# A change to a kernel

A Trainium2 kernel in raw Bass. Each change is traced through the code before it is run; then its result is given, and at the end why.

## The inputs

From the reference program:

~~~python
kernel_name = 'mk_xattn_ffn_d1_seqx_r8_42ee46'
~~~

The reference program's inputs, by name, type and shape:

~~~text
x: float32 [16, 100, 256]
ctx_2048: float32 [16, 1444, 256]
L0_xattn_Wq: float32 [256, 256]
L0_xattn_bq: float32 [256]
L0_xattn_Wkv: float32 [256, 512]
L0_xattn_bkv: float32 [512]
L0_xattn_Wp: float32 [256, 256]
L0_xattn_bp: float32 [256]
L0_ffn_Wr: float32 [256, 8]
L0_ffn_br: float32 [8]
L0_ffn_W1: float32 [256, 1024]
L0_ffn_b1: float32 [1024]
L0_ffn_W2: float32 [1024, 256]
L0_ffn_b2: float32 [256]
L0_ffn_A1: float32 [8, 16, 256]
L0_ffn_B1: float32 [8, 1024, 16]
L0_ffn_A2: float32 [8, 16, 1024]
L0_ffn_B2: float32 [8, 256, 16]
~~~

## The kernel

This version passes the check below. Parts that the changes do not touch are left out, as marked.

~~~python
from contextlib import ExitStack
import concourse.bass as bass
import numpy as np
from concourse import mybir
F32 = mybir.dt.float32
BF16 = mybir.dt.bfloat16
F16 = mybir.dt.float16
ALU = mybir.AluOpType
ACT = mybir.ActivationFunctionType
AX = mybir.AxisListType
RMAX = bass.bass_isa.ReduceOp.max
ds = bass.ds
P = 128
BATCH, SEQ, D = 16, 100, 256
H, HD = 16, 16
NQ = BATCH * SEQ
NK = 16 * 1444
E, R, FF = 8, 16, 1024
DC = D // P
FC = FF // P
LORA_SCALE = 2.0
EPS = 1e-5
QMAX = 127.0
PMAX = 255.0
SMIN = 1e-8
RNE = 12582912.0
INT_STEP = 2.0 ** -24
QT_TILES = 13
NQP = QT_TILES * P
XTILES = 16
TPS = 4
STEP = TPS * P
Q_STEPS = XTILES // TPS
K_STEPS = NK // STEP
STEPS = Q_STEPS + K_STEPS + 1
RING = 3
LOOP_AT = Q_STEPS + 1
LOOP_N = (STEPS - 1 - RING - LOOP_AT) // RING
BODIES = 12
CHUNKS = 2 * BODIES
CSTEP = 962
CSIZE = NK - (CHUNKS - 1) * CSTEP
CHALF = CSIZE // 2
JOBS = 2 * QT_TILES
BLOCKS, BODY_C = 4, 3
QB = NQ // BLOCKS
GROUPS, GT = 15, 4
BTILES = GROUPS * GT
TILES = BODY_C * BTILES + 1
LASTK = NK - P
DUP = BODY_C * BTILES * P - LASTK
YR = 5
LAG_SUM, LAG_PV = 2, 3
SINGLE = (2, 6, 10, 14)
JOBS_AT = [1 if s in SINGLE else 2 for s in range(GROUPS)]
REGION = BTILES * P
REGIONS = [(0, REGION), (REGION, REGION), (2 * REGION, NK - 2 * REGION)]
KROWS = ((0, 0), (16, 0), (32, 0), (48, 1), (64, 1), (80, 2))
QROWS = ((0, 0), (16, 1), (32, 2), (48, 0), (64, 1), (80, 0))
NROW = 6 * HD
MROW = NROW + 3
VCH = 20
VPARTS = GROUPS // 5
SLOTS_BLOCK = BODY_C * JOBS + 2
SLOTS_HEAD = BLOCKS * SLOTS_BLOCK + 2
assert sum(JOBS_AT) == JOBS and CSIZE % 2 == 0 and DUP == 64
assert Q_STEPS + 1 + RING * LOOP_N <= STEPS - 2
EPI_SLOT = 6
ITEMS = FC * E
BATCH_I = 8
AR, CR = 4, 16
R_STEPS = 8 + 2 * 9 + 1
class Step:
    def __init__(self, first, i=None):
        self.first, self.i = first, i
        self.n = first if i is None else first + RING * i
        self.r = first % RING
    def uses(self, since):
        u = (self.first - since) // RING + 1
        return u if self.i is None else u + self.i
    def __add__(self, k):
        return Step(self.first + k, self.i)
def prep_slots(eng, slot):
    for k in range(-1, LOOP_AT):
        slot(Step(k))
    with eng.Fori(0, LOOP_N) as i:
        for s in range(RING):
            slot(Step(LOOP_AT + s, i))
    for k in range(LOOP_AT + RING * LOOP_N, STEPS + 1):
        slot(Step(k))
def has(k, first=0):
    return k.i is not None or first <= k.first < STEPS
def build(nc, x, ctx, Wq, bq, Wkv, bkv, Wp, bp, Wr, br, W1, b1, W2, b2, A1, B1, A2, B2, out):
    stack = ExitStack()
    with stack:
        def sem(name):
            return stack.enter_context(nc.semaphore(name))
        def dram(name, shape, dt):
            return nc.dram_tensor(name, shape, dt, kind="Internal").ap()
        def tensors(st):
            return lambda name, shape, dt: st.enter_context(nc.sbuf_tensor(name, shape, dt))
        kT_d = dram("kT_parts", (3, D, NK), BF16)
        qT_d = dram("qT_parts", (3, D, XTILES * P), BF16)
        v32_d = dram("v_float", (TILES * P, D), F32)
        v_d = dram("v_int", (H * 9, P, VCH * HD), F16)
        vx_d = dram("v_int_last", (H, P, HD), F16)
        x_rows, ctx_rows = x.rearrange("b s d -> (b s) d"), ctx.rearrange("b s d -> (b s) d")
        psum = stack.enter_context(nc.psum_tensor("psum", [P, 8, 512], F32))
        sb = tensors(stack)
        identf = sb("identf", [P, P], F32)
        identb = sb("identb", [P, P], BF16)
        ones = sb("ones", [P, 1], F32)
        ones_x = sb("ones_x", [P, 1], F32)
        sel = sb("sel", [P, HD + 1], F32)
        vabs = sb("vabs", [P, D], F32)
        vscale = sb("vscale", [P, D], F32)
        vinv = sb("vinv", [P, D], F32)
        vmax = sb("vmax", [P, D], F32)
        O = sb("O", [SEQ, BLOCKS * H + 1, BLOCKS, HD], F32)
        with ExitStack() as st:
            sb = tensors(st)
            src = sb("src", [P, RING, TPS, D], F32)
            srcT = sb("srcT", [P, RING, DC, STEP], F32)
            kv = sb("kv", [P, RING, TPS, 2 * D], F32)
            kq = sb("kq", [P, RING, TPS * H, HD], F32)
            kscale = sb("kscale", [P, RING, TPS * H], F32)
# ... lines 127 to 135 left out
            xsq = sb("xsq", [P, QT_TILES, D], F32)
            stat = sb("stat", [P, 3, QT_TILES], F32)
        with ExitStack() as st:
            sb = tensors(st)
            K3 = sb("K3", [P, 2, NK], BF16)
            QT = sb("QT", [P, 3, NQP], BF16)
            mpart = sb("mpart", [P, QT_TILES, CHUNKS], F32)
            mx = sb("mx", [P, 3, QT_TILES], F32)
            m3 = sb("m3", [P, 3, QT_TILES], BF16)
            mT = sb("mT", [3 * QT_TILES, P], BF16)
            vwin = sb("vwin", [P, VPARTS, VCH, HD], F16)
            vxw = sb("vxw", [P, HD], F16)
            pv_s = sb("pv_s", [P, QB], F32)
# ... lines 149 to 210 left out
        src_turned, src_copied = sem("src_turned"), sem("src_copied")
        projected, biased = sem("projected"), sem("biased")
        abs_done, scale_done, inv_done, scaled, rounded_k, kprime = (
            sem("abs_done"), sem("scale_done"), sem("inv_done"), sem("scaled"), sem("rounded_k"), sem("kprime"))
        k_turned, part0, rest0, part1, part2 = sem("k_turned"), sem("part0"), sem("rest0"), sem("part1"), sem("part2")
        v_step_max, v_max = sem("v_step_max"), sem("v_max")
        k_stored = [sem(f"k_stored{r}") for r in range(RING)]
        v_stored = [sem(f"v_stored{r}") for r in range(RING)]
        v_absmax, v_scaled = sem("v_absmax"), sem("v_scaled")
        vin_in, vin_scaled, vo_ready, vo_stored = sem("vin_in"), sem("vin_scaled"), sem("vo_ready"), sem("vo_stored")
        vx_in, vx_scaled, vx_round, vx_zero, vx_stored = sem("vx_in"), sem("vx_scaled"), sem("vx_round"), sem("vx_zero"), sem("vx_stored")
        k_in = [sem(f"k_in{r}") for r in range(3)]
        q_in, m_in = sem("q_in"), sem("m_in")
        v_in = [sem(f"v_in{q}") for q in range(VPARTS)]
        vxw_in = sem("vxw_in")
        main_init, ones_ready, ring_init = sem("main_init"), sem("ones_ready"), sem("ring_init")
        s1_ready, s1_free = sem("s1_ready"), sem("s1_free")
        m_step, m3_ready, mt_copied = sem("m_step"), sem("m3_ready"), sem("mt_copied")
# ... lines 229 to 244 left out
        def wait_prep_stores(eng):
            for r in range(RING):
                last = Step(STEPS - 1 - (STEPS - 1 - r) % RING)
                eng.wait_ge(k_stored[r], 48 * last.uses(r))
                eng.wait_ge(v_stored[r], 16 * last.uses(Q_STEPS + (r - Q_STEPS) % RING))
        def kv_psum(j):
            return psum[:, 2 + j, :]
        ct_psum, kt_psum = psum[:, 0:2, :], psum[:, 6:8, :]
        def s1_buf(n):
            return psum[:, 2 * (n % 2):2 * (n % 2) + 2, :]
        def s2_bank(j):
            return psum[:, 4 + j % 2, 0:QB]
        PV, SUM = psum[:, 6, 0:QB], psum[:, 7, 0:QB]
        def block_of(h, b):
            return BLOCKS * h + b
        def groups_before(h, b, c):
            return BODY_C * GROUPS * block_of(h, b) + GROUPS * c
        def tiles_before(h, b, c):
            return TILES * block_of(h, b) + 1 + BTILES * c
        def body_of(h, b, c):
            return BODIES * h + BODY_C * b + c
        PRO_SLOTS = BODIES * JOBS + 2
        def s1_at(h, b, c, pass1):
            if pass1:
                return PRO_SLOTS + SLOTS_HEAD * h + SLOTS_BLOCK * b + JOBS * c
            return PRO_SLOTS + SLOTS_HEAD * (H - 1) + 2 * b
        def bodies(eng, body, head_start=lambda h, pass1: None):
            with eng.Fori(0, H - 1) as h:
                head_start(h, True)
                with eng.Fori(0, BLOCKS) as b:
                    body(h, b, 0, True)
                    with eng.Fori(1, BODY_C) as c:
                        body(h, b, c, True, later=True)
                body(h, None, None, True)
            head_start(H - 1, False)
            with eng.Fori(0, BLOCKS) as b:
                body(H - 1, b, 0, False)
                with eng.Fori(1, BODY_C) as c:
                    body(H - 1, b, c, False, later=True)
        FW = 16 * (10 + E + E * DC)
        T2 = psum[:, 4:6, 0:QB]
        def item(i):
            pair, e, f2 = i // (2 * E), i % (2 * E) // 2, i % 2
            return 2 * pair + f2, e, 2 * (pair % 2) + f2
# ... lines 289 to 395 left out
            def then(ins):
                nonlocal n
                n += 1
                ins.then_inc(r_step, 1)
                dve.wait_ge(r_step, n)
            def per_row(v):
                return v.unsqueeze(2).to_broadcast([SEQ, BATCH, E])
# ... lines 403 to 513 left out
            def t2_batch(b, k):
                pe.wait_ge(c_made, AR + ITEMS * b + BATCH_I * (k + 1))
                if k == 0:
                    pe.wait_ge(t2_copied, b)
                for f2 in range(2):
                    for g in range(4):
                        i = BATCH_I * k + 2 * g + f2
                        f, e, _ = item(i)
                        last = pe.matmul(psum[32 * g:32 * g + R, 4 + e // 4, 0:QB], a2T[:, f, e * R:(e + 1) * R],
                                         act_c[:, i % CR, :], start=(f == 0), stop=(f == FC - 1), skip_group_check=True)
                last.then_inc(t2_done_c, 1)
# ... lines 525 to 566 left out
        def _(sp):
# ... lines 568 to 574 left out
            def key_row(k):
                if k.i is None and k.first == STEPS - 1:
                    return NK - STEP
                return (k.n - Q_STEPS) * STEP
            def load(k):
                if not has(k, Q_STEPS):
                    return
                if k.i is not None or k.first >= Q_STEPS + RING:
                    sp.wait_ge(src_turned, k.n - RING + 1)
                sp.dma_start(src[:, k.r, :, :], ctx_rows[ds(key_row(k), STEP), :].rearrange("(t p) d -> p t d", p=P))\
                    .then_inc(src_in[k.r], 16)
            def store_v(k):
                if not has(k, Q_STEPS):
                    return
                sp.wait_ge(biased, TPS * (k.n + 1))
                if k.i is None and k.first == STEPS - 1:
                    sp.dma_start(v32_d[(TILES - 1) * P:TILES * P, :], kv[:, k.r, TPS - 1, D:2 * D])\
                        .then_inc(v_stored[k.r], 16)
                else:
                    sp.dma_start(v32_d[ds(key_row(k), STEP), :].rearrange("(t p) d -> p t d", p=P),
                                 kv[:, k.r, :, D:2 * D]).then_inc(v_stored[k.r], 16)
            def store_k(k):
                if not has(k):
                    return
                for i, made in enumerate((part0, part1, part2)):
                    sp.wait_ge(made, k.n + 1)
                    sp.sem_inc(sp_passed, 1)
                    new = 0
                    if k.i is None and k.first < Q_STEPS:
                        dst = qT_d[i, :, k.first * STEP:(k.first + 1) * STEP]
                    elif k.i is None and k.first == STEPS - 1:
                        new = STEP - NK % STEP
                        dst = kT_d[i, :, NK - STEP + new:NK]
                    else:
                        dst = kT_d[i, :, ds(key_row(k), STEP)]
                    sp.dma_start(dst.rearrange("(c p) n -> p c n", p=P), part[i][:, k.r, :, new:STEP])\
                        .then_inc(k_stored[k.r], 16)
            def slot(k):
                load(k + RING)
                store_v(k)
                store_k(k + -1)
            prep_slots(sp, slot)
            wait_prep_stores(sp)
            sp.wait_ge(k_turned, STEPS)
            sp.wait_ge(v_max, STEPS - Q_STEPS)
            def load_region(head, parity, r):
                at, size = REGIONS[r]
                for row, i in KROWS:
                    sp.dma_start(K3[row:row + HD, parity, at:at + size],
                                 kT_d[i, ds(head * HD, HD), at:at + size]).then_inc(k_in[r], 16)
            def load_q(head, ring):
                for row, i in QROWS:
                    sp.dma_start(QT[row:row + HD, ring, :], qT_d[i, ds(head * HD, HD), 0:NQP]).then_inc(q_in, 16)
            load_q(0, 0)
            for r in range(3):
                load_region(0, 0, r)
            sp.wait_ge(q_in, 96)
            load_q(1, 1)
            for r in range(3):
                sp.wait_ge(k_in[r], 96)
                load_region(1, 1, r)
            with sp.Fori(0, 9) as c:
                sp.wait_ge(vo_ready, c)
                sp.dma_start(vin[:], v32_d[ds(c * VCH * P, VCH * P), :].rearrange("(t p) d -> p t d", p=P))\
                    .then_inc(vin_in, 16)
                sp.wait_ge(vo_ready, c + 1)
                sp.dma_start(v_d.rearrange("(h c) p n -> c p h n", c=9)[ds(c, 1), :, :, :].rearrange("c p h n -> (c p) h n"),
                             vo[:].rearrange("p h t d -> p h (t d)")).then_inc(vo_stored, 16)
            sp.dma_start(vinx[:], v32_d[(TILES - 1) * P:TILES * P, :]).then_inc(vx_in, 16)
            sp.wait_ge(vx_zero, 1)
            sp.dma_start(vx_d.rearrange("h p d -> p h d"), vox[:]).then_inc(vx_stored, 16)
            sp.wait_ge(vx_stored, 16)
            sp.wait_ge(vo_stored, 16 * 9)
            for q in range(VPARTS):
                sp.dma_start(vwin[:, q, :, :].rearrange("p t d -> p (t d)"), v_d[q, :, :]).then_inc(v_in[q], 16)
            sp.dma_start(vxw[:], vx_d[0, :, :]).then_inc(vxw_in, 16)
            def next_values(h, b, c, last):
                carry = 0 if last else (BODY_C * b + c + 1) // BODIES
                for q in range(VPARTS):
                    sp.wait_ge(pv_done, YR + groups_before(h, b, c) + 5 * (q + 1))
                    sp.dma_start(vwin[:, q, :, :].rearrange("p t d -> p (t d)"),
                                 v_d[ds((h + carry) * 9 + 3 * ((c + 1) % BODY_C) + q, 1), :, :]
                                 .rearrange("a p n -> (a p) n")).then_inc(v_in[q], 16)
            def blocks(h, b, last, refill):
                head = (h if last else h + (b + 1) // BLOCKS)
                for c in range(BODY_C):
                    next_values(h, b, c, last)
                    if c == 0:
                        sp.wait_ge(pv_done_x, block_of(h, b) + 1)
                        sp.dma_start(vxw[:], vx_d[ds(head, 1), :, :].rearrange("a p n -> (a p) n"))\
                            .then_inc(vxw_in, 16)
                    if refill:
                        nxt = (h + 2) % H
                        load_region(nxt, h % 2, c)
            with sp.Fori(0, H - 1) as h:
                sp.wait_ge(q_in, 96 * (h + 2))
                load_q((h + 2) % H, (h + 2) % 3)
                with sp.Fori(0, BLOCKS - 1) as b:
                    blocks(h, b, False, False)
                blocks(h, BLOCKS - 1, False, True)
            with sp.Fori(0, BLOCKS) as b:
                blocks(H - 1, b, True, False)
            sp.wait_ge(s1_free, 2 + s1_at(H - 1, BLOCKS, 0, False) + 2)
            sp.dma_start(x1[:], x.rearrange("b s d -> s b d")).then_inc(x1_in, 16)
            sp.dma_start(wp[:], Wp.rearrange("(c p) n -> p c n", p=P)).then_inc(fw_in, 16)
            sp.dma_start(bp_r[:], bp.partition_broadcast(SEQ)).then_inc(fw_in, 16)
            sp.dma_start(wr[:], Wr.rearrange("(c p) n -> p c n", p=P)).then_inc(fw_in, 16)
            sp.dma_start(br_r[:], br.partition_broadcast(SEQ)).then_inc(fw_in, 16)
            sp.dma_start(w1[:], W1.rearrange("(c p) n -> p c n", p=P)).then_inc(fw_in, 16)
# ... lines 684 to 694 left out
            with sp.Fori(0, BLOCKS) as b:
                sp.wait_ge(block_done, b + 1)
                sp.dma_start(out.rearrange("b s d -> s b d")[:, ds(BLOCKS * b, BLOCKS), :], res[:]).then_inc(out_stored, 16)
            sp.wait_ge(out_stored, 16 * BLOCKS)
        @block.gpsimd
        def _(pool):
            pool.memset(identf[:], 0.0).then_inc(zeroed, 1)
            pool.memset(identb[:], 0.0).then_inc(zeroed, 1)
            pool.memset(sel[:], 0.0).then_inc(zeroed, 1)
            pool.memset(ones[:], INT_STEP).then_inc(zeroed, 1)
            pool.memset(ones_x[:], INT_STEP).then_inc(zeroed, 1)
            pool.memset(xn[:, QT_TILES:XTILES, :], 0.0).then_inc(zeroed, 1)
            pool.wait_ge(zeroed, 6)
            pool.memset(xn[NQ % P:P, QT_TILES - 1, :], 0.0).then_inc(zeroed, 1)
            pool.wait_ge(zeroed, 7)
            diag = dict(compare_op=ALU.not_equal, fill=1.0, base=0, pattern=[[-1, P]], channel_multiplier=1)
            pool.affine_select(out=identf[:], in_=identf[:], **diag).then_inc(ident_ready, 1)
            pool.affine_select(out=identb[:], in_=identb[:], **diag).then_inc(ident_ready, 1)
            for g in range(4):
                pool.affine_select(out=sel[:, 0:HD], in_=sel[:, 0:HD], compare_op=ALU.not_equal, fill=1.0,
                                   base=-32 * g, pattern=[[-1, HD]], channel_multiplier=1).then_inc(zeroed, 1)
                pool.wait_ge(zeroed, 8 + 2 * g)
                pool.affine_select(out=sel[:, HD:HD + 1], in_=sel[:, HD:HD + 1], compare_op=ALU.not_equal, fill=1.0,
                                   base=-32 * g, pattern=[[-1, 1]], channel_multiplier=1).then_inc(zeroed, 1)
                pool.wait_ge(zeroed, 9 + 2 * g)
            pool.memset(ones_x[0:DUP, :], 0.0).then_inc(ident_ready, 1)
            def slot(k):
                if has(k):
# ... lines 723 to 727 left out
                    for t in range(TPS):
                        last = pool.tensor_tensor(
                            out3[:, t, :, :], view[:, t, :, :],
                            kinv[:, k.r, t * H:(t + 1) * H].unsqueeze(2).to_broadcast([P, H, HD]), ALU.mult)
                    last.then_inc(scaled, 1)
                    pool.wait_ge(rounded_k, k.n + 1)
                    pool.tensor_tensor(kq[:, k.r, :, :], kq[:, k.r, :, :],
                                       kscale[:, k.r, :].unsqueeze(2).to_broadcast([P, TPS * H, HD]), ALU.mult)\
                        .then_inc(kprime, 1)
                j = k + -1
                if has(j):
                    pool.wait_ge(part1, j.n + 1)
                    if j.i is not None or j.first >= RING:
# ... lines 741 to 743 left out
            prep_slots(pool, slot)
            pool.wait_ge(v_max, STEPS - Q_STEPS)
            pool.partition_all_reduce(vabs[:], vmax[:], P, RMAX).then_inc(v_absmax, 1)
            pool.wait_ge(k_turned, STEPS)
            wait_prep_stores(pool)
            pool.wait_ge(v_scaled, 2)
# ... lines 750 to 753 left out
            pool.wait_ge(vx_in, 16)
            pool.tensor_tensor(vinx[:], vinx[:], vinv[:], ALU.mult).then_inc(vx_scaled, 1)
            pool.wait_ge(vx_round, 1)
            pool.memset(vox[0:DUP, :, :], 0.0).then_inc(vx_zero, 1)
            two_ones = float(np.array([0x3F803F80], np.uint32).view(np.float32)[0])
            for parity in range(2):
                pool.memset(K3[NROW:MROW, parity, :].bitcast(F32), two_ones).then_inc(ones_ready, 1)
            pool.wait_ge(vx_stored, 16)
            pool.wait_ge(vo_stored, 16 * 9)
# ... lines 763 to 783 left out
        def _(act):
# ... lines 785 to 788 left out
            act.mul(bq_r[:], bq_r[:], HD ** -0.5).then_inc(wq_scaled, 1)
            def slot(k):
                j = k + 1
                if has(j):
                    act.wait_ge(src_turned, j.n + 1)
                    if j.i is not None or j.first >= RING:
                        act.wait_ge(projected, TPS * (j.n - RING + 1))
                    act.activation(srcT[:, j.r, :, :], ct_psum, ACT.Copy).then_inc(src_copied, 1)
                j = k + -1
                if has(j):
                    act.wait_ge(k_turned, j.n + 1)
                    if j.i is not None or j.first >= RING:
                        act.wait_ge(k_stored[j.r], 48 * (j.uses(j.r) - 1))
                        act.wait_ge(part2, j.n - RING + 1)
                    act.activation(part[0][:, j.r, :, :], kt_psum, ACT.Copy).then_inc(part0, 1)
                    act.wait_ge(rest0, j.n + 1)
                    act.activation(part[1][:, j.r, :, :], rest[:, j.r, :, :], ACT.Copy).then_inc(part1, 1)
            prep_slots(act, slot)
            def mt_copy(head, at):
                act.wait_ge(s1_ready, at + 2)
                act.wait_ge(m_in, 16 * head)
                act.activation(mT[:], psum[0:3 * QT_TILES, 0, :].bitcast(BF16)[:, 0:P], ACT.Copy)\
                    .then_inc(mt_copied, 1)
                act.wait_ge(mt_copied, head + 1)
                act.sem_inc(s1_free, 2)
                act.dma_start(QT[NROW:MROW, head % 3, :].rearrange("r (t c) -> r t c", c=P), mT[:]).then_inc(m_in, 16)
            mt_copy(0, PRO_SLOTS - 2)
            act.wait_ge(vx_stored, 16)
# ... lines 817 to 820 left out
            act.wait_ge(table_ready, 1)
            def body(h, b, c, pass1, later=False):
                if b is None:
                    mt_copy(h + 1, s1_at(h, BLOCKS, 0, True))
# ... lines 825 to 851 left out
        def _(dve):
# ... lines 853 to 874 left out
            def slot(k):
                if has(k):
# ... lines 877 to 883 left out
                    for j in range(TPS):
                        dve.wait_ge(projected, TPS * k.n + j + 1)
                        dve.tensor_tensor(kv[:, k.r, j, 0:width], kv_psum(j)[:, 0:width], bias[:], ALU.add)\
                            .then_inc(biased, 1)
                    dve.wait_ge(biased, TPS * (k.n + 1))
                    dve.tensor_reduce(kinv[:, k.r, :].rearrange("p (t h) -> p t h", t=TPS),
                                      kv[:, k.r, :, 0:D].rearrange("p t (h d) -> p t h d", h=H), AX.X, ALU.max,
# ... lines 891 to 894 left out
                    dve.wait_ge(scale_done, k.n + 1)
                    dve.reciprocal(kinv[:, k.r, :], kscale[:, k.r, :]).then_inc(inv_done, 1)
                    if not query:
                        dve.wait_ge(v_max, k.n - Q_STEPS)
                        dve.tensor_reduce(vmax4[:], kv[:, k.r, :, D:2 * D].rearrange("p t d -> p d t"), AX.X,
                                          ALU.max, apply_absolute_value=True).then_inc(v_step_max, 1)
# ... lines 901 to 907 left out
                if has(k):
                    if not query:
                        dve.wait_ge(v_step_max, k.n - Q_STEPS + 1)
                        dve.tensor_tensor(vmax[:], vmax[:], vmax4[:], ALU.max).then_inc(v_max, 1)
                    dve.wait_ge(scaled, k.n + 1)
                    dve.tensor_scalar(kq[:, k.r, :, :], kq[:, k.r, :, :], RNE, -RNE, ALU.add, ALU.add)\
                        .then_inc(rounded_k, 1)
            prep_slots(dve, slot)
            dve.wait_ge(v_absmax, 1)
            dve.tensor_scalar(vscale[:], vabs[:], 1.0 / QMAX, SMIN, ALU.mult, ALU.max).then_inc(v_scaled, 1)
            dve.wait_ge(v_scaled, 1)
            dve.reciprocal(vinv[:], vscale[:]).then_inc(v_scaled, 1)
            dve.wait_ge(k_turned, STEPS)
            dve.memset(PV, 0.0).then_inc(main_init, 1)
            dve.memset(SUM, 1.0).then_inc(main_init, 1)
            wait_prep_stores(dve)
            def job(cp, t, j, at, n):
                dve.wait_ge(s1_ready, at + n + 1)
                dve.tensor_reduce(mpart[:, t, ds(2 * cp + j, 1)], s1_buf(n)[:, :, 0:CHALF], AX.XY, ALU.max)\
                    .then_inc(s1_free, 1)
            def maxima(head, at):
                dve.wait_ge(s1_free, 2 + at)
                steps = 5 * head
                dve.tensor_reduce(mx[:, 0, :], mpart[:], AX.X, ALU.max).then_inc(m_step, 1)
                dve.wait_ge(m_step, steps + 1)
                dve.tensor_scalar(mx[:, 1, :], mx[:, 0, :], -1.0, float(np.log(PMAX)), ALU.mult, ALU.add)\
                    .then_inc(m_step, 1)
                dve.wait_ge(m_step, steps + 2)
                dve.wait_ge(mt_copied, head)
                dve.tensor_copy(m3[:, 0, :], mx[:, 1, :]).then_inc(m_step, 1)
                dve.wait_ge(m_step, steps + 3)
                dve.tensor_tensor(mx[:, 2, :], mx[:, 1, :], m3[:, 0, :], ALU.subtract).then_inc(m_step, 1)
                dve.wait_ge(m_step, steps + 4)
                dve.tensor_copy(m3[:, 1, :], mx[:, 2, :]).then_inc(m_step, 1)
                dve.wait_ge(m_step, steps + 5)
                dve.tensor_tensor(m3[:, 2, :], mx[:, 2, :], m3[:, 1, :], ALU.subtract).then_inc(m3_ready, 1)
            with dve.Fori(0, 9) as cp:
                for n in range(JOBS):
                    job(cp, n % QT_TILES, n // QT_TILES, JOBS * cp, n)
                dve.wait_ge(vin_scaled, cp + 1)
                dve.wait_ge(vo_stored, 16 * cp)
                dve.tensor_scalar(vo[:].rearrange("p h t d -> p t h d"), vin[:].rearrange("p t (h d) -> p t h d", h=H),
                                  RNE, -RNE, ALU.add, ALU.add).then_inc(vo_ready, 1)
            dve.wait_ge(vx_scaled, 1)
            dve.tensor_scalar(vox[:].rearrange("p h d -> p (h d)"), vinx[:], RNE, -RNE, ALU.add, ALU.add)\
# ... lines 953 to 957 left out
            def outputs(B, at, n):
                dve.wait_ge(s1_ready, at + n + 2)
                view = s1_buf(n)[0:SEQ, 0, 0:32 * BLOCKS].rearrange("p (s k) -> p s k", k=32)
                dve.reciprocal(rsum[:], view[:, :, HD]).then_inc(rsum_done, 1)
                dve.wait_ge(rsum_done, B + 1)
                dve.tensor_tensor(O[:, ds(B, 1), :, :].rearrange("p a s d -> p (a s) d"), view[:, :, 0:HD],
                                  rsum[:].unsqueeze(2).to_broadcast([SEQ, BLOCKS, HD]), ALU.mult).then_inc(s1_free, 2)
            def body(h, b, c, pass1, later=False):
                if b is None:
                    maxima(h + 1, s1_at(h, BLOCKS, 0, True))
# ... lines 968 to 986 left out
        def _(pe):
# ... lines 988 to 992 left out
            def slot(k):
# ... lines 994 to 1005 left out
                if has(k):
                    query = k.i is None and k.first < Q_STEPS
                    width = D if query else 2 * D
                    pe.wait_ge(src_copied, k.n + 1)
                    for t in range(TPS):
                        if k.i is not None or k.first >= 1:
                            pe.wait_ge(biased, TPS * (k.n - 1) + t + 1)
                        for c in range(DC):
                            w = wq[:, c, :] if query else wkv[:, c, :]
# ... lines 1015 to 1022 left out
                    for c in range(DC):
                        for t in range(TPS):
                            rows = kq[:, j.r, t * H + c * H // DC:t * H + (c + 1) * H // DC, :].rearrange("p h d -> p (h d)")
                            last = pe.transpose(kt_psum[:, c, t * P:(t + 1) * P], rows, identf[:])
                    last.then_inc(k_turned, 1)
            prep_slots(pe, slot)
            def job(head, cp, t, j, at, n):
                pe.wait_ge(s1_free, at + n + 1)
                for k in range(2):
                    last = pe.matmul(s1_buf(n)[:, k, 0:CHALF], QT[0:NROW, head % 3, t * P:(t + 1) * P],
                                     K3[0:NROW, head % 2, ds((2 * cp + j) * CSTEP + k * CHALF, CHALF)],
                                     start=True, stop=True)
                last.then_inc(s1_ready, 1)
            def maxima(head, at):
                pe.wait_ge(m3_ready, head + 1)
                pe.wait_ge(s1_free, at + 2)
                pe.transpose(psum[0:3 * QT_TILES, 0, :].bitcast(BF16)[:, 0:P], m3[:].rearrange("p a t -> p (a t)"),
                             identb[:]).then_inc(s1_ready, 2)
            pe.wait_ge(main_init, 2)
            pe.wait_ge(q_in, 96)
            pe.wait_ge(k_in[0], 96)
            pe.wait_ge(k_in[1], 96)
            pe.wait_ge(k_in[2], 96)
            pe.wait_ge(src_copied, STEPS)
            pe.wait_ge(biased, TPS * STEPS)
            pe.wait_ge(rest0, STEPS)
            pe.sem_inc(s1_free, 2)
            pe.sem_inc(exp_done, 2)
            pe.sem_inc(summed, YR - LAG_SUM)
            pe.sem_inc(rounded_y, YR)
            pe.sem_inc(pv_done, YR - LAG_PV)
            with pe.Fori(0, BODIES) as cp:
                for n in range(JOBS):
                    job(0, cp, n % QT_TILES, n // QT_TILES, JOBS * cp, n)
            maxima(0, PRO_SLOTS - 2)
            pe.wait_ge(ones_ready, 2)
            pe.wait_ge(ring_init, 2)
            pe.wait_ge(v_in[VPARTS - 1], 16)
            def turn_out(B, at, n):
                pe.wait_ge(evicted, 2 * (B + 1))
                pe.wait_ge(s1_free, at + n + 1)
                for s in range(BLOCKS):
                    pe.matmul(s1_buf(n)[0:SEQ, 0, 32 * s:32 * s + HD], pv_s[:, s * SEQ:(s + 1) * SEQ], sel[:, 0:HD],
                              start=True, stop=True, skip_group_check=True)
                    last = pe.matmul(s1_buf(n)[0:SEQ, 0, 32 * s + HD:32 * s + HD + 1], sum_s[:, s * SEQ:(s + 1) * SEQ],
                                     sel[:, HD:HD + 1], start=True, stop=True, skip_group_check=True)
                last.then_inc(s1_ready, 2)
            def sum_group(T, g, start):
                if g >= 0:
                    pe.wait_ge(exp_done, 2 + T + GT * (g + 1))
                for j in range(GT):
                    last = pe.matmul(SUM[32 * j:32 * j + 1, :], ones[:], y[:, g % YR, j, :],
                                     start=(start and j > 0), stop=True, skip_group_check=True)
                last.then_inc(summed, 1)
            def value_group(before, g, start):
                if g >= 0 and g % 5 == 0:
                    pe.wait_ge(v_in[g // 5], 16 * (before + 1))
                pe.wait_ge(rounded_y, YR + g + 1 + GROUPS * before)
                for j in range(GT):
                    last = pe.matmul(PV[32 * j:32 * j + HD, :], vwin[:, g % GROUPS // 5, GT * (g % 5) + j, :],
                                     xh[:, g % YR, j, :],
                                     start=(start and j > 0), stop=True, skip_group_check=True)
                last.then_inc(pv_done, 1)
            def body(h, b, c, pass1, later=False):
# ... lines 1087 to 1092 left out
                T = tiles_before(h, b, c)
                queries = QT[0:MROW, h % 3, ds(b * QB, QB)]
                done = extra = 0
                def score_tile(s, j):
                    if s < GROUPS:
                        t = GT * s + j
                        pe.wait_ge(exp_done, T + t + 1)
                        pe.matmul(s2_bank(j), K3[0:MROW, h % 2, ds(c * REGION + t * P, P)], queries,
                                  start=True, stop=True).then_inc(s2_ready, 1)
                def next_jobs(count):
                    nonlocal done
                    for _ in range(count if pass1 else 0):
                        job(h + 1, BODY_C * b + c, done % QT_TILES, done // QT_TILES, at, done + extra)
                        done += 1
                for s in range(GROUPS):
                    if s == GROUPS // 2 and pass1 and not later:
                        pe.wait_ge(k_in[1], 96 * (h + 2))
                        pe.wait_ge(k_in[2], 96 * (h + 2))
                    if s == 0 and not later:
                        pe.wait_ge(exp_done, T + 1)
                        pe.matmul(s2_bank(1), K3[0:MROW, h % 2, LASTK:NK], queries, start=True, stop=True)\
                            .then_inc(s2_ready, 1)
                    score_tile(s, 0)
                    g = s - LAG_SUM
# ... lines 1117 to 1141 left out
                    next_jobs(JOBS_AT[s] - 1)
                    if not later and s == EPI_SLOT:
                        turn_out(block_of(h, b), at, done)
                        extra = 2
            def head_start(h, pass1):
                pe.wait_ge(m_in, 16 * (h + 1))
                pe.wait_ge(k_in[1], 96 * (h + 1))
                pe.wait_ge(k_in[2], 96 * (h + 1))
                if pass1:
                    pe.wait_ge(q_in, 96 * (h + 2))
                    pe.wait_ge(k_in[0], 96 * (h + 2))
                else:
                    pe.wait_ge(k_in[0], 96 * (h + 1))
                pe.sem_inc(pe_passed, 1)
            bodies(pe, body, head_start)
            pe.wait_ge(exp_done, 2 + tiles_before(H, 0, 0) - 1)
            for g in range(-LAG_SUM, 0):
                sum_group(0, g, False)
            for g in range(-LAG_PV, 0):
# ... lines 1161 to 1163 left out
_INS = ['x', 'ctx_2048', 'L0_xattn_Wq', 'L0_xattn_bq', 'L0_xattn_Wkv', 'L0_xattn_bkv', 'L0_xattn_Wp', 'L0_xattn_bp',
        'L0_ffn_Wr', 'L0_ffn_br', 'L0_ffn_W1', 'L0_ffn_b1', 'L0_ffn_W2', 'L0_ffn_b2', 'L0_ffn_A1', 'L0_ffn_B1',
        'L0_ffn_A2', 'L0_ffn_B2']
_OUTS = [((16, 100, 256), 'float32')]
def kernel(**inputs):
# ... lines 1169 to 1174 left out
    for name in _INS:
        a = _np.ascontiguousarray(inputs[name])
        arrays[f"in_{name}_dram"] = a
        args.append(nc.dram_tensor(f"in_{name}_dram", a.shape, _mybir.dt.from_np(a.dtype), kind="ExternalInput").ap())
    for i, (shape, dtype) in enumerate(_OUTS):
        dt = _mybir.dt.from_np(_np.dtype(dtype))
        args.append(nc.dram_tensor(f"out_{i}_dram", shape, dt, kind="ExternalOutput").ap())
# ... lines 1182 to 1186 left out
~~~

## The check

Each version is built for the chip and then run in the instruction-level simulator with its race detector on. The run must end, and the outputs must be finite and agree with the reference within bounds. A version can fail by a data race, a semaphore race, a deadlock, NaN or inf, wrong values, a read of memory that it has not written, or a refusal by the build. The simulator fills memory that was never written with NaN and refuses most reads of bytes that still belong to an earlier tile.

## Change 1, to the kernel above

~~~diff
--- before.py
+++ after.py
@@ -59,6 +59,9 @@
 QROWS = ((0, 0), (16, 1), (32, 2), (48, 0), (64, 1), (80, 0))
 NROW = 6 * HD
 MROW = NROW + 3
+SROWS = (0, 16, 32, 64, 80, 96)
+HALVES = ((0, 48), (64, 112))
+QS_PARTS = ((0, 7), (7, QT_TILES))
 VCH = 20
 VPARTS = GROUPS // 5
 SLOTS_BLOCK = BODY_C * JOBS + 2
@@ -101,6 +104,7 @@
             return lambda name, shape, dt: st.enter_context(nc.sbuf_tensor(name, shape, dt))
         kT_d = dram("kT_parts", (3, D, NK), BF16)
         qT_d = dram("qT_parts", (3, D, XTILES * P), BF16)
+        qi_d = dram("q_int", (D, NQP), BF16)
         v32_d = dram("v_float", (TILES * P, D), F32)
         v_d = dram("v_int", (H * 9, P, VCH * HD), F16)
         vx_d = dram("v_int_last", (H, P, HD), F16)
@@ -116,6 +120,9 @@
         vscale = sb("vscale", [P, D], F32)
         vinv = sb("vinv", [P, D], F32)
         vmax = sb("vmax", [P, D], F32)
+        qint = sb("qint", [P, QT_TILES, D], BF16)
+        qintT = sb("qintT", [P, DC, NQP], BF16)
+        qstep = sb("qstep", [P, H, XTILES], F32)
         O = sb("O", [SEQ, BLOCKS * H + 1, BLOCKS, HD], F32)
         with ExitStack() as st:
             sb = tensors(st)
@@ -139,6 +146,8 @@
             sb = tensors(st)
             K3 = sb("K3", [P, 2, NK], BF16)
             QT = sb("QT", [P, 3, NQP], BF16)
+            QS = sb("QS", [P, NQP], BF16)
+            K1 = sb("K1", [P, 2, 512], BF16)
             mpart = sb("mpart", [P, QT_TILES, CHUNKS], F32)
             mx = sb("mx", [P, 3, QT_TILES], F32)
             m3 = sb("m3", [P, 3, QT_TILES], BF16)
@@ -219,6 +228,9 @@
         v_absmax, v_scaled = sem("v_absmax"), sem("v_scaled")
         vin_in, vin_scaled, vo_ready, vo_stored = sem("vin_in"), sem("vin_scaled"), sem("vo_ready"), sem("vo_stored")
         vx_in, vx_scaled, vx_round, vx_zero, vx_stored = sem("vx_in"), sem("vx_scaled"), sem("vx_round"), sem("vx_zero"), sem("vx_stored")
+        qi_kept, qs_kept, qi_turned, qi_copied, qi_stored = (
+            sem("qi_kept"), sem("qs_kept"), sem("qi_turned"), sem("qi_copied"), sem("qi_stored"))
+        k1_in, qs_in = [sem(f"k1_in{j}") for j in range(2)], [sem(f"qs_in{j}") for j in range(2)]
         k_in = [sem(f"k_in{r}") for r in range(3)]
         q_in, m_in = sem("q_in"), sem("m_in")
         v_in = [sem(f"v_in{q}") for q in range(VPARTS)]
@@ -250,6 +262,8 @@
         def kv_psum(j):
             return psum[:, 2 + j, :]
         ct_psum, kt_psum = psum[:, 0:2, :], psum[:, 6:8, :]
+        def qi_psum(c):
+            return psum[:, 2 * c:2 * c + 2, :].rearrange("p a n -> p (a n)").bitcast(BF16)
         def s1_buf(n):
             return psum[:, 2 * (n % 2):2 * (n % 2) + 2, :]
         def s2_bank(j):
@@ -614,7 +628,10 @@
                 store_v(k)
                 store_k(k + -1)
             prep_slots(sp, slot)
+            sp.wait_ge(qi_copied, DC)
+            sp.dma_start(qi_d.rearrange("(c p) n -> p c n", p=P), qintT[:]).then_inc(qi_stored, 16)
             wait_prep_stores(sp)
+            sp.wait_ge(qi_stored, 16)
             sp.wait_ge(k_turned, STEPS)
             sp.wait_ge(v_max, STEPS - Q_STEPS)
             def load_region(head, parity, r):
@@ -625,6 +642,21 @@
             def load_q(head, ring):
                 for row, i in QROWS:
                     sp.dma_start(QT[row:row + HD, ring, :], qT_d[i, ds(head * HD, HD), 0:NQP]).then_inc(q_in, 16)
+            def load_qs(head, piece):
+                first, end = QS_PARTS[piece]
+                for row in SROWS:
+                    sp.dma_start(QS[row:row + HD, first * P:end * P], qi_d[ds(head * HD, HD), first * P:end * P])\
+                        .then_inc(qs_in[piece], 16)
+            def load_k1(head, cp, j):
+                for k, (top, end) in enumerate(HALVES):
+                    keys = ds((2 * cp + j) * CSTEP + k * CHALF, CHALF)
+                    sp.dma_start(K1[top:end, j, 0:CHALF], kT_d[:, ds(head * HD, HD), keys]).then_inc(k1_in[j], 16)
+            def after_job(slot):
+                sp.wait_ge(s1_ready, slot + 1)
+            for piece in range(2):
+                load_qs(0, piece)
+            for j in range(2):
+                load_k1(0, 0, j)
             load_q(0, 0)
             for r in range(3):
                 load_region(0, 0, r)
@@ -637,20 +669,48 @@
                 sp.wait_ge(vo_ready, c)
                 sp.dma_start(vin[:], v32_d[ds(c * VCH * P, VCH * P), :].rearrange("(t p) d -> p t d", p=P))\
                     .then_inc(vin_in, 16)
+                after_job(JOBS * c + QT_TILES - 1)
+                load_k1(0, c + 1, 0)
+                after_job(JOBS * c + JOBS - 1)
+                load_k1(0, c + 1, 1)
                 sp.wait_ge(vo_ready, c + 1)
                 sp.dma_start(v_d.rearrange("(h c) p n -> c p h n", c=9)[ds(c, 1), :, :, :].rearrange("c p h n -> (c p) h n"),
                              vo[:].rearrange("p h t d -> p h (t d)")).then_inc(vo_stored, 16)
             sp.dma_start(vinx[:], v32_d[(TILES - 1) * P:TILES * P, :]).then_inc(vx_in, 16)
             sp.wait_ge(vx_zero, 1)
             sp.dma_start(vx_d.rearrange("h p d -> p h d"), vox[:]).then_inc(vx_stored, 16)
+            for c in range(9, BODIES):
+                after_job(JOBS * c + QT_TILES - 1)
+                load_k1((c + 1) // BODIES, (c + 1) % BODIES, 0)
+                if c == BODIES - 1:
+                    after_job(JOBS * c + QT_TILES + QS_PARTS[0][1] - 1)
+                    load_qs(1, 0)
+                after_job(JOBS * c + JOBS - 1)
+                load_k1((c + 1) // BODIES, (c + 1) % BODIES, 1)
+                if c == BODIES - 1:
+                    load_qs(1, 1)
             sp.wait_ge(vx_stored, 16)
             sp.wait_ge(vo_stored, 16 * 9)
             for q in range(VPARTS):
                 sp.dma_start(vwin[:, q, :, :].rearrange("p t d -> p (t d)"), v_d[q, :, :]).then_inc(v_in[q], 16)
             sp.dma_start(vxw[:], vx_d[0, :, :]).then_inc(vxw_in, 16)
-            def next_values(h, b, c, last):
+            def next_values(h, b, c, last, head_end):
                 carry = 0 if last else (BODY_C * b + c + 1) // BODIES
+                base = s1_at(h, b, c, True) + 2
+                nxt = BODY_C * b + c + 1
+                head = h + 1 + nxt // BODIES
                 for q in range(VPARTS):
+                    if not last and q == 0:
+                        after_job(base + QT_TILES - 1)
+                        load_k1(head % H, nxt % BODIES, 0)
+                    if not last and q == 1 and head_end:
+                        after_job(base + QT_TILES + QS_PARTS[0][1] - 1)
+                        load_qs((h + 2) % H, 0)
+                    if not last and q == 2:
+                        after_job(base + JOBS - 1)
+                        load_k1(head % H, nxt % BODIES, 1)
+                        if head_end:
+                            load_qs((h + 2) % H, 1)
                     sp.wait_ge(pv_done, YR + groups_before(h, b, c) + 5 * (q + 1))
                     sp.dma_start(vwin[:, q, :, :].rearrange("p t d -> p (t d)"),
                                  v_d[ds((h + carry) * 9 + 3 * ((c + 1) % BODY_C) + q, 1), :, :]
@@ -658,7 +718,7 @@
             def blocks(h, b, last, refill):
                 head = (h if last else h + (b + 1) // BLOCKS)
                 for c in range(BODY_C):
-                    next_values(h, b, c, last)
+                    next_values(h, b, c, last, refill and c == BODY_C - 1)
                     if c == 0:
                         sp.wait_ge(pv_done_x, block_of(h, b) + 1)
                         sp.dma_start(vxw[:], vx_d[ds(head, 1), :, :].rearrange("a p n -> (a p) n"))\
@@ -674,6 +734,10 @@
                 blocks(h, BLOCKS - 1, False, True)
             with sp.Fori(0, BLOCKS) as b:
                 blocks(H - 1, b, True, False)
+            for j in range(2):
+                sp.wait_ge(k1_in[j], 32 * (BODIES * H + 1))
+            for piece in range(2):
+                sp.wait_ge(qs_in[piece], 96 * (H + 1))
             sp.wait_ge(s1_free, 2 + s1_at(H - 1, BLOCKS, 0, False) + 2)
             sp.dma_start(x1[:], x.rearrange("b s d -> s b d")).then_inc(x1_in, 16)
             sp.dma_start(wp[:], Wp.rearrange("(c p) n -> p c n", p=P)).then_inc(fw_in, 16)
@@ -731,6 +795,8 @@
                             kinv[:, k.r, t * H:(t + 1) * H].unsqueeze(2).to_broadcast([P, H, HD]), ALU.mult)
                     last.then_inc(scaled, 1)
                     pool.wait_ge(rounded_k, k.n + 1)
+                    if k.i is None and k.first < Q_STEPS:
+                        pool.wait_ge(qi_kept, k.first + 1)
                     pool.tensor_tensor(kq[:, k.r, :, :], kq[:, k.r, :, :],
                                        kscale[:, k.r, :].unsqueeze(2).to_broadcast([P, TPS * H, HD]), ALU.mult)\
                         .then_inc(kprime, 1)
@@ -804,6 +870,9 @@
                     act.wait_ge(rest0, j.n + 1)
                     act.activation(part[1][:, j.r, :, :], rest[:, j.r, :, :], ACT.Copy).then_inc(part1, 1)
             prep_slots(act, slot)
+            act.wait_ge(qi_turned, 1)
+            for c in range(DC):
+                act.activation(qintT[:, c, :], qi_psum(c)[:, 0:NQP], ACT.Copy).then_inc(qi_copied, 1)
             def mt_copy(head, at):
                 act.wait_ge(s1_ready, at + 2)
                 act.wait_ge(m_in, 16 * head)
@@ -912,6 +981,14 @@
                     dve.wait_ge(scaled, k.n + 1)
                     dve.tensor_scalar(kq[:, k.r, :, :], kq[:, k.r, :, :], RNE, -RNE, ALU.add, ALU.add)\
                         .then_inc(rounded_k, 1)
+                    if query:
+                        dve.tensor_scalar(qstep[:, :, TPS * k.first:TPS * (k.first + 1)],
+                                          kscale[:, k.r, :].rearrange("p (t h) -> p h t", t=TPS), -1.0, None, ALU.mult)\
+                            .then_inc(qs_kept, 1)
+                        n = min(TPS, QT_TILES - TPS * k.first)
+                        dve.wait_ge(rounded_k, k.n + 1)
+                        dve.tensor_copy(qint[:, TPS * k.first:TPS * k.first + n, :].rearrange("p t d -> p (t d)"),
+                                        kq[:, k.r, 0:n * H, :].rearrange("p h d -> p (h d)")).then_inc(qi_kept, 1)
             prep_slots(dve, slot)
             dve.wait_ge(v_absmax, 1)
             dve.tensor_scalar(vscale[:], vabs[:], 1.0 / QMAX, SMIN, ALU.mult, ALU.max).then_inc(v_scaled, 1)
@@ -927,19 +1004,21 @@
                     .then_inc(s1_free, 1)
             def maxima(head, at):
                 dve.wait_ge(s1_free, 2 + at)
-                steps = 5 * head
+                steps = 6 * head
                 dve.tensor_reduce(mx[:, 0, :], mpart[:], AX.X, ALU.max).then_inc(m_step, 1)
                 dve.wait_ge(m_step, steps + 1)
-                dve.tensor_scalar(mx[:, 1, :], mx[:, 0, :], -1.0, float(np.log(PMAX)), ALU.mult, ALU.add)\
-                    .then_inc(m_step, 1)
+                dve.tensor_tensor(mx[:, 2, :], mx[:, 0, :],
+                                  qstep[:, ds(head, 1), 0:QT_TILES].rearrange("p a t -> p (a t)"), ALU.mult).then_inc(m_step, 1)
                 dve.wait_ge(m_step, steps + 2)
+                dve.tensor_scalar(mx[:, 1, :], mx[:, 2, :], float(np.log(PMAX)), None, ALU.add).then_inc(m_step, 1)
+                dve.wait_ge(m_step, steps + 3)
                 dve.wait_ge(mt_copied, head)
                 dve.tensor_copy(m3[:, 0, :], mx[:, 1, :]).then_inc(m_step, 1)
-                dve.wait_ge(m_step, steps + 3)
+                dve.wait_ge(m_step, steps + 4)
                 dve.tensor_tensor(mx[:, 2, :], mx[:, 1, :], m3[:, 0, :], ALU.subtract).then_inc(m_step, 1)
-                dve.wait_ge(m_step, steps + 4)
+                dve.wait_ge(m_step, steps + 5)
                 dve.tensor_copy(m3[:, 1, :], mx[:, 2, :]).then_inc(m_step, 1)
-                dve.wait_ge(m_step, steps + 5)
+                dve.wait_ge(m_step, steps + 6)
                 dve.tensor_tensor(m3[:, 2, :], mx[:, 2, :], m3[:, 1, :], ALU.subtract).then_inc(m3_ready, 1)
             with dve.Fori(0, 9) as cp:
                 for n in range(JOBS):
@@ -1026,11 +1105,23 @@
                             last = pe.transpose(kt_psum[:, c, t * P:(t + 1) * P], rows, identf[:])
                     last.then_inc(k_turned, 1)
             prep_slots(pe, slot)
-            def job(head, cp, t, j, at, n):
+            pe.wait_ge(src_copied, STEPS)
+            pe.wait_ge(biased, TPS * STEPS)
+            pe.wait_ge(qi_kept, Q_STEPS)
+            for c in range(DC):
+                for t in range(QT_TILES):
+                    last = pe.transpose(qi_psum(c)[:, t * P:(t + 1) * P], qint[:, t, c * P:(c + 1) * P], identb[:])
+            last.then_inc(qi_turned, 1)
+            def job(head, cp, t, j, at, n, first=False):
+                if t == 0:
+                    pe.wait_ge(k1_in[j], 32 * (BODIES * head + cp + 1))
+                for piece in range(2):
+                    if first and j == 0 and t == QS_PARTS[piece][0]:
+                        pe.wait_ge(qs_in[piece], 96 * (head + 1))
                 pe.wait_ge(s1_free, at + n + 1)
                 for k in range(2):
-                    last = pe.matmul(s1_buf(n)[:, k, 0:CHALF], QT[0:NROW, head % 3, t * P:(t + 1) * P],
-                                     K3[0:NROW, head % 2, ds((2 * cp + j) * CSTEP + k * CHALF, CHALF)],
+                    top, end = HALVES[k]
+                    last = pe.matmul(s1_buf(n)[:, k, 0:CHALF], QS[top:end, t * P:(t + 1) * P], K1[top:end, j, 0:CHALF],
                                      start=True, stop=True)
                 last.then_inc(s1_ready, 1)
             def maxima(head, at):
@@ -1039,10 +1130,6 @@
                 pe.transpose(psum[0:3 * QT_TILES, 0, :].bitcast(BF16)[:, 0:P], m3[:].rearrange("p a t -> p (a t)"),
                              identb[:]).then_inc(s1_ready, 2)
             pe.wait_ge(main_init, 2)
-            pe.wait_ge(q_in, 96)
-            pe.wait_ge(k_in[0], 96)
-            pe.wait_ge(k_in[1], 96)
-            pe.wait_ge(k_in[2], 96)
             pe.wait_ge(src_copied, STEPS)
             pe.wait_ge(biased, TPS * STEPS)
             pe.wait_ge(rest0, STEPS)
@@ -1053,7 +1140,7 @@
             pe.sem_inc(pv_done, YR - LAG_PV)
             with pe.Fori(0, BODIES) as cp:
                 for n in range(JOBS):
-                    job(0, cp, n % QT_TILES, n // QT_TILES, JOBS * cp, n)
+                    job(0, cp, n % QT_TILES, n // QT_TILES, JOBS * cp, n, first=True)
             maxima(0, PRO_SLOTS - 2)
             pe.wait_ge(ones_ready, 2)
             pe.wait_ge(ring_init, 2)
@@ -1102,12 +1189,9 @@
                 def next_jobs(count):
                     nonlocal done
                     for _ in range(count if pass1 else 0):
-                        job(h + 1, BODY_C * b + c, done % QT_TILES, done // QT_TILES, at, done + extra)
+                        job(h + 1, BODY_C * b + c, done % QT_TILES, done // QT_TILES, at, done + extra, not later)
                         done += 1
                 for s in range(GROUPS):
-                    if s == GROUPS // 2 and pass1 and not later:
-                        pe.wait_ge(k_in[1], 96 * (h + 2))
-                        pe.wait_ge(k_in[2], 96 * (h + 2))
                     if s == 0 and not later:
                         pe.wait_ge(exp_done, T + 1)
                         pe.matmul(s2_bank(1), K3[0:MROW, h % 2, LASTK:NK], queries, start=True, stop=True)\
@@ -1145,13 +1229,9 @@
                         extra = 2
             def head_start(h, pass1):
                 pe.wait_ge(m_in, 16 * (h + 1))
-                pe.wait_ge(k_in[1], 96 * (h + 1))
-                pe.wait_ge(k_in[2], 96 * (h + 1))
-                if pass1:
-                    pe.wait_ge(q_in, 96 * (h + 2))
-                    pe.wait_ge(k_in[0], 96 * (h + 2))
-                else:
-                    pe.wait_ge(k_in[0], 96 * (h + 1))
+                pe.wait_ge(q_in, 96 * (h + 1))
+                for r in range(3):
+                    pe.wait_ge(k_in[r], 96 * (h + 1))
                 pe.sem_inc(pe_passed, 1)
             bodies(pe, body, head_start)
             pe.wait_ge(exp_done, 2 + tiles_before(H, 0, 0) - 1)
~~~

### Trace

1. Hunks in order.
- Constants `SROWS`, `HALVES`, `QS_PARTS`.
- DRAM `qi_d`; SBUF `qint`, `qintT`, `qstep`, `QS`, `K1`.
- Semaphores `qi_*`, `qs_kept`, `k1_in[2]`, `qs_in[2]`.
- `qi_psum(c)`, banks 0-1 and 2-3.
- SP: store of `qi_d`, loaders `load_qs`/`load_k1`, refills in the `Fori(0, 9)` loop, in `range(9, BODIES)` and in `next_values`, and final waits.
- Pool: wait on `qi_kept`. ACT: copy to `qintT`.
- DVE: `qstep` and `qint` writes, `maxima` with six steps.
- PE: transposes of `qint`, `job` on `QS`/`K1`, removal of the start waits on `q_in`/`k_in`, removal of the mid-body waits on `k_in[1]`, `k_in[2]`, and a reduced `head_start`.

2. Query integers. `dve.tensor_copy(qint...)` follows `dve.wait_ge(rounded_k, k.n + 1)`, and Pool rescales `kq` in place only after `pool.wait_ge(qi_kept, k.first + 1)`. At first = 3, n = min(4, 13 - 12) = 1, so all 13 tiles are written. Integers up to 127 are exact in BF16. `qs_kept` has no visible waiter. Its write precedes the `qi_kept` copy on the same engine, whose queue is strict FIFO. `qi_kept` reaches PE, then SP through `qi_copied`, then the jobs and DVE, long before `maxima` reads `qstep`. That read is ordered.

3. PSUM for the transposes. 13 * 128 = 1664 BF16 elements over two banks of 1024; tile 8 starts at 1024, so no output crosses a bank. `biased` at `TPS * STEPS` frees banks 2-5. ACT's reads end at `qi_copied` 2, which SP waits for before storing `qi_d`. The first job's `k1_in` and `qs_in` waits are behind that store, so a job cannot overwrite banks still being read.

4. The new matmul. Operands start at partitions 0 and 64, 48 rows each. Do two row tiles share a bank? k = 0 writes bank 0 or 2 and k = 1 writes bank 1 or 3, so the Trainium skill's PSUM page warning about different row tiles in one bank does not apply. Width: CSIZE = 23104 - 23 * 962 = 978, CHALF = 489, inside 512. `K1[top:end, j, 0:CHALF]` takes 3 * 16 * 489 elements into 48 * 489, the part index outermost, which matches `SROWS` repeating the same integer rows. The passing `mT` to `QT` copy already pairs [39,128] with [3,13,128], so equal counts with different shapes are accepted. Rows 48-63 are never read.

5. `K1` reuse. The prologue loads 32 per `k1_in[j]`. At c = 0 SP waits `s1_ready` 13 (job 12, the last with j = 0), then loads body 1; it waits 26, then loads j = 1. PE waits 32 * (12 * head + cp + 1): 32, 64, and so on. Every new load follows a job that already waited for the full previous load, so counts never mix. In a main body with c = 0, jobs by the end of s = 6 number 2+2+1+2+2+2+1 = 12, so `turn_out` takes slots 12 and 13 and job 12 is at s1_at + 14. `base + QT_TILES - 1` is s1_at + 14, equal. In total 1 + 12 + 15 * 12 = 193 loads, matching `32 * (BODIES * H + 1)`.

6. `QS` reuse. Piece 0 is reloaded after job 13 + 6 = 19, its last reader; piece 1 after job 25. Heads 0 and 1 come from the prologue and head h + 2 from iteration h, so `96 * (head + 1)` is right, and 17 loads fit the final wait. Each reload follows jobs that waited for the previous one.

7. Could SP deadlock? In trip c of the nine, PE has its `K1` from trip c - 1, and DVE drains its jobs before it needs `vin_scaled`. The waits for `vx_zero` precede loads for body 10, while body 9's keys are loaded already; `vox` precedes whatever DVE jobs are in the omitted lines. In the main loop, job 25 finishes at s = 14 before SP waits `pv_done` for group 15, which comes in the next body, whose j = 0 keys are already loaded. No cycle is visible.

8. `maxima`. Steps 1 to 6 give exactly six `m_step` increments, matching `6 * head`. The positive scale commutes with the maximum, and `qstep` carries the minus sign.

9. `q_in` after the removals. SP itself has `sp.wait_ge(q_in, 96)` before `load_q(1, 1)` and `sp.wait_ge(q_in, 96 * (h + 2))` before the load of head h + 2. PE's 96 * (h + 1) can therefore be met only by the intended loads. This one holds.

10. `k_in` after the removals. Does anything keep consecutive loads apart? SP waits `k_in[r]` 96 once, before `load_region(1, 1, r)`. In iteration h = 0, `blocks(h, BLOCKS - 1, False, True)` issues `load_region(2, 0, c)` after `next_values`, whose waits are on `s1_ready` and `pv_done`.
 Before the change, iteration 0 could not get there without head 1's load complete: `head_start(0)` waited `k_in[0]` 192, and `pe.wait_ge(k_in[1], 96 * (h + 2))` with its `k_in[2]` twin waited 192 in mid-body. These are gone, and jobs read `K1` instead of `K3`, so `pv_done` no longer implies them.
 `head_start(0)` now waits only 96 on each region. The first wait for 192 is in `head_start(1)`, after SP may have issued head 2's six DMAs on the same `k_in[0]` or `k_in[1]`.

11. Does queue order save it? The Trainium skill's DMA page says completion is not FIFO per issuing engine, and that two DMAs in flight sharing a semaphore let the later one's increments fill the earlier one's count. Hence 192 on `k_in[0]` can be reached by part of head 1's increments plus some of head 2's. PE then reads `K3[0:MROW, 1, ...]` with no proof that head 1 landed. The same holds for later h: head h + 2's loads of regions 0 and 1 are issued with nothing having waited 96 * (h + 2). The later `K1` and `QS` loads use other semaphores and prove nothing about `k_in`.

12. Might an unseen line wait? The omitted lines of PE `body` and the other engines cannot be checked; every printed wait for the second load is removed by the diff. In time head 1's data would land far earlier, so values would probably be right, and the fault would show as the ordering complaint.

13. Weighing. The new buffers, their counts and the arithmetic close. The remaining fault is the lost ordering between successive loads on `k_in[r]`: the wait for 192 in `head_start(1)` can be met by different increments. It exists on every schedule as a missing order, whatever the timing. The associated unproved `K3` read is secondary. The forecast is a semaphore race.

Verdict before the run: it fails with a semaphore race (chance of passing: 20 in 100).

### Result

The version passed the check. It also gave the right result on a Trainium2 chip.

## Why change 1 passed

A near version failed with a semaphore race:

~~~text
SemaphoreRace: The program ends on core 0 but no engine of the core is ordered after these semaphore increments. Wait for each on core 0 before the program ends (a plain Pool drain also waits for Pool's own DMAs):
  semaphore $153 k1_in0: SP (I-1062) (incremented it to 6160), SP (I-1067) (incremented it to 6176)
  semaphore $154 k1_in1: SP (I-1108) (incremented it to 6160), SP (I-1113) (incremented it to 6176)
~~~

From that version to this one:

~~~diff
--- before.py
+++ after.py
@@ -735,4 +735,8 @@
             with sp.Fori(0, BLOCKS) as b:
                 blocks(H - 1, b, True, False)
+            for j in range(2):
+                sp.wait_ge(k1_in[j], 32 * (BODIES * H + 1))
+            for piece in range(2):
+                sp.wait_ge(qs_in[piece], 96 * (H + 1))
             sp.wait_ge(s1_free, 2 + s1_at(H - 1, BLOCKS, 0, False) + 2)
             sp.dma_start(x1[:], x.rearrange("b s d -> s b d")).then_inc(x1_in, 16)
~~~

The easiest place to break is the end of SP's `K1` stream. Each `k1_in[j]` gets 1 + 12 + 15 * 12 = 193 loads of 32, so 6176. PE's last job, head 15 body 11, waits for 32 * 192 = 6144. The last load, issued for a head that does not exist, has no reader; `sp.wait_ge(k1_in[j], 32 * (BODIES * H + 1))` collects it. The near version lacks that line, and the message names exactly 6160 and 6176. The deciding rule there is the message's: every DMA increment must be ordered before the program ends.

The removed `k_in` waits do not reopen a race. The Trainium skill's DMA page says a semaphore write lands after every earlier write from that SDMA engine, and a 16-partition or 128-partition copy uses all 16. `load_region` and the later `vin` and `vwin` loads are such copies on SP's queue. SP's waits on `vo_ready`, and later on `pv_done`, depend on them, so head 1 has landed before head 2 is issued.

The message fits this in part: the 17th `qs_in` load, made of 16-partition copies, was also unwaited, yet is not listed. `K1` copies, with outer sizes 3 and 48, would use 3 engines, and they are listed although waited 16-engine `vwin` loads follow them. Likely the checker credits queue order here for the increments of the 16-engine copies and not for those of the 3-engine `K1` copies; the message does not say so.

The trace in hindsight. Step 11 went wrong: it asked "Does queue order save it?" and in effect answered no from "completion is not FIFO per issuing engine", which the page illustrates with a later copy on one engine. The later copies here use all 16, and nobody counted k for them. A chain was available: `load_region(1, 1, r)`, then the `vin` load, then `sp.wait_ge(vo_ready, c + 1)`, though the wait on `vin_in` is in omitted lines. Wholly printed, for head 1 and for later heads, are the `vwin` loads, PE's `v_in` wait, and SP's `pv_done` wait. So step 10's claim that `pv_done` no longer implies head 1's load is false too, and so is step 11's that the later `QS` loads, which use all 16 engines, prove nothing about `k_in`.

A count would also have warned: `k_in[r]` receives 17 loads, while the last printed wait, in `head_start`, is 96 * 16, before and after the change. As far as it is printed, the passing kernel already leaves a load to that ordering.

Step 12 says every printed wait for the second load is removed, yet `head_start(1)` still waits for 192, as step 10 states. Step 5 computed 193 correctly, but did not name the end-of-program wait as the risk. The second fault named, an unproved `K3` read, is absent from the passing version by the same chain.

To carry over. When waits on a reused DMA semaphore are removed, look for a later waited copy on the same queue that uses the same SDMA engines before calling a race; the listed `K1` loads show that a copy on fewer engines may still be reported. When a stream prefetches past its last reader, check that the final increments are waited for.
